# A change to a kernel

A Trainium2 kernel in raw Bass. Each change is traced through the code before it is run; then its result is given, and at the end why.

## The inputs

From the reference program:

~~~python
kernel_name = 'mk_xattn_ffn_d2_seqx_r4_a936d3'
~~~

The reference program's inputs, by name, type and shape:

~~~text
x: float32 [8, 256, 512]
ctx_2048: float32 [8, 256, 512]
mask_Bx1x2048_fk1: float32 [8, 1, 512]
mask_BxSx4224_bf0: bool [8, 256, 1056]
L0_xattn_Wq: float32 [256, 256]
L0_xattn_bq: float32 [256]
L0_xattn_Wk: float32 [256, 256]
L0_xattn_bk: float32 [256]
L0_xattn_Wv: float32 [256, 256]
L0_xattn_bv: float32 [256]
L0_ffn_weight1: bfloat16 [1408, 512]
L0_ffn_weight2: bfloat16 [1408, 512]
L0_ffn_weight3: bfloat16 [512, 1408]
L1_xattn_wq: float32 [512, 512]
L1_xattn_wk: float32 [512, 512]
L1_xattn_wv: float32 [512, 512]
L1_xattn_wo: float32 [512, 512]
L1_ffn_w1: float32 [1408, 512]
L1_ffn_w2: float32 [1408, 512]
L1_ffn_w3: float32 [512, 1408]
~~~

## The kernel

This version passes the check below. Parts that the changes do not touch are left out, as marked.

~~~python
from contextlib import ExitStack
import concourse.bass as bass
from concourse import mybir
F32 = mybir.dt.float32
BF16 = mybir.dt.bfloat16
FP16 = mybir.dt.float16
ALU = mybir.AluOpType
ACT = mybir.ActivationFunctionType
AX = mybir.AxisListType
P = 128
B = 8
S = 256
D = 512
F = 1408
DK = D // P
SK = S // P
FK = F // P
HEADS = 16
HD = S // HEADS
# ... lines 20 to 22 left out
NEG = 1.0e6
Q_PART = [0, 0, 0, 1, 1, 2]
K_PART = [0, 1, 2, 0, 1, 0]
MASK_ROW = len(Q_PART) * HD
MASK_ROWS = 9
MAX_ROW = MASK_ROW + MASK_ROWS
STACK = MAX_ROW + 3
LEVEL = [-1.0, -0.6953125, -0.5234375, -0.39453125, -0.28515625, -0.1845703125, -0.09130859375, 0.0,
         0.07958984375, 0.1611328125, 0.24609375, 0.337890625, 0.44140625, 0.5625, 0.72265625, 1.0]
FROM = [None, -0.84375, -0.60546875, -0.45703125, -0.337890625, -0.234375, -0.1376953125, -0.04541015625,
        0.0400390625, 0.12060546875, 0.2041015625, 0.29296875, 0.390625, 0.50390625, 0.64453125, 0.86328125]
QB = 64
BLOCKS = F * D // QB
BPP = BLOCKS // P
SP_P = 88
ROUND = 1.5 * 2.0 ** 23
XS = 1024.0
HS = 64.0
# ... lines 41 to 50 left out
class Chain:
    def __init__(self, eng, sem, base=0):
        self.eng, self.sem, self.base, self.n = eng, sem, base, 0
    def __call__(self, instruction):
        instruction.then_inc(self.sem, 1)
        self.n += 1
        self.eng.wait_ge(self.sem, self.base + self.n)
def make_tools(nc, ctx):
    def sb(name, shape, dt):
        return ctx.enter_context(nc.sbuf_tensor(name, shape, dt))
    def ps(name, shape, dt=F32):
        return ctx.enter_context(nc.psum_tensor(name, shape, dt))
    def sem(name):
        return ctx.enter_context(nc.semaphore(name))
    return sb, ps, sem
# ... lines 66 to 77 stand in the diff
        pk = sb("super_peak", [SP_P, 3, P], F32)
        ones = sb("ones", [P, P], F32)
        psum_ = sb("peak_sum", [SP_P, 3], F32)
        mean = sb("peak_mean", [SP_P, 3], BF16)
        cen = sb("centred", [SP_P, 3, P], BF16)
        top = sb("centred_peak", [SP_P, 6], F32)
        qf = sb("qf", [SP_P, 6], BF16)
        rq = sb("qf_inv", [SP_P, 6], F32)
# ... lines 86 to 297 stand in the diff
        wq = sb("wq", [P, SK, S], F32)
        wk = sb("wk", [P, SK, S], F32)
        wv = sb("wv", [P, SK, S], F32)
# ... lines 301 to 319 left out
        qf = [sb(f"qf{i}", [P, D], F32) for i in range(2)]
# ... lines 321 to 352 left out
        MISC = {
# ... lines 354 to 383 left out
        block = ctx.enter_context(nc.Block())
# ... lines 385 to 513 left out
                        x = nc.tensor.matmul(pM[0:3 * G, P * tt:P * (tt + 1)], nmp[:, :, :, tt], keep["identb"][:],
                                             start=True, stop=True)
# ... lines 516 to 779 left out
            nc.vector.tensor_scalar(bq4[:], bq[:], 0.25, None, ALU.mult).then_inc(s["bias"], 1)
# ... lines 781 to 812 left out
def dense_block(nc, keep, dram, A, out):
    with ExitStack() as ctx:
        sb, ps, sem = make_tools(nc, ctx)
# ... lines 816 to 824 left out
        xl = sb("xl", [P, DK, S], FP16)
        xt = sb("xt", [P, DK, S], F32)
# ... lines 827 to 839 stand in the diff
        v = [sb(f"v{h}", [P, SK, D], F32) for h in range(2)]
        cn = [sb(f"cn{h}", [P, SK, D], F32) for h in range(2)]
# ... lines 842 to 846 left out
        bias = sb("bias", [P, SK], F32)
        rsum = [sb(f"rsum{h}", [P, SK], F32) for h in range(2)]
        rinv = sb("rinv", [P, SK], F32)
        bank = [ps(f"double{i}", [P, 2, D]) for i in range(4)]
# ... lines 851 to 857 left out
        dve_did = sem("dve_did")
        ln_var = sem("ln_var2")
        ln_rstd = sem("ln_rstd2")
# ... lines 861 to 872 stand in the diff
        JOBS = (ups(0, 0) + [("turn", 0, 1, 0), ("down", 0, 0, 0)] + ups(0, 1)
                + [("turn", 1, 0, 0), ("down", 0, 1, 0), ("k", 1, 0, 0), ("q", 1, 0, 0), ("v", 1, 0, 0), ("turn", 1, 1, 0),
# ... lines 875 to 877 left out
                + ups(2, 0) + [("turn", 2, 1, 0), ("down", 2, 0, 0)] + ups(2, 1)
# ... lines 879 to 889 left out
        def at(n):
# ... lines 891 to 914 left out
        c_src = A["ctx"].rearrange("b (k p) d -> b p k d", p=P)
        ct_src = A["ctxt"].rearrange("b (k p) t -> b p k t", p=P)
# ... lines 917 to 923 stand in the diff
                sp.dma_start(wat[n][:], A[f"a1w{n}t"].rearrange("(k p) e -> p k e", p=P)).then_inc(w_in, 16)
            def contexts(it, h):
                sp.dma_start(cn[h][:], c_src[2 * it + h]).then_inc(c_in[h], 16)
                sp.dma_start(ct[h][:], ct_src[2 * it + h]).then_inc(c_in[h], 16)
            def body(it, last=False):
                for h in range(2):
                    wait(sp, made, made_at(it, find("av", 1, h)) - N)
                    contexts(it, h)
                for h in range(2):
                    sp.wait_ge(dve_did, dve_at(it, find("down", 2, h)) - (last and h == 1))
                    sp.dma_start(o_dst[2 * it + h], x[:, h]).then_inc(x_out[h], 16)
                    sp.wait_ge(x_out[h], 16 * (it + 1))
                    if not last:
                        sp.dma_start(x[:, h], x_src[2 * it + 2 + h]).then_inc(x_in[h], 16)
            body(0)
            with sp.Fori(1, B // 2 - 1) as it:
                body(it)
            body(B // 2 - 1, True)
        @block.tensor
        def _(pe):
            def turned_by(n):
                job = JOBS[n]
# ... lines 946 to 958 left out
            def turn(it, l, h, ps_, ln_no):
# ... lines 960 to 963 left out
                        y = nc.tensor.transpose(ps_[:, k // 2, c:c + P], xn[:, t, P * k:P * (k + 1)], keep["identf"][:])
                return y
            def product(it, job, ps_):
                kind, l, h, i = job
                if kind == "up":
                    if i == 0:
                        pe.wait_ge(dve_did, turn_count("dve", it, l, h))
                    w = keep["f0"] if l == 0 else keep["f1"]
                    f0, m = UPS[i]
                    for e in range(m):
                        for n in range(2):
                            for k in range(DK):
                                for part in (xh, xl):
                                    y = nc.tensor.matmul(ps_[:, e, S * n:S * (n + 1)], w[n][:, k, P * (f0 + e):P * (f0 + e + 1)],
                                                         part[:, k, :], start=(k == 0 and part is xh),
                                                         stop=(k == DK - 1 and part is xl))
# ... lines 980 to 986 stand in the diff
                        for r in range(parts):
                            for t in range(SK):
# ... lines 989 to 1025 left out
                if kind == "av":
                    pe.wait_ge(act_did, act_at(it, find("pt", 1, h)))
# ... lines 1028 to 1034 left out
                pe.wait_ge(act_did, act_at(it, find("av", 1, h)))
                for t in range(SK):
                    for k in range(DK):
# ... lines 1038 to 1052 stand in the diff
                        continue
                    free(it, n)
                    if job[0] == "turn":
# ... lines 1056 to 1065 left out
        def _(act):
            def part(it, n, job, count):
                kind, l, h, i = job
                src = bank[n % 4]
                act.wait_ge(made, count)
                flat = src[:].rearrange("p a b -> p (a b)")
# ... lines 1072 to 1102 left out
        def _(pool):
            nc.gpsimd.memset(halfpow[:], -0.5).then_inc(const, 1)
            pool.wait_ge(const, 1)
            def power(n):
                pool.wait_ge(ln_var, n + 1)
                wait(pool, ln_done, 2 * n)
                nc.gpsimd.tensor_tensor(rstd[:], mv[:, :, 1], halfpow[:], ALU.pow).then_inc(ln_rstd, 1)
            power(0)
            with pool.Fori(1, 3 * B) as n:
                power(n)
        @block.vector
        def _(dve):
            def norm(it, l, h, step):
# ... lines 1116 to 1133 left out
                for k in range(SK):
                    nc.vector.tensor_scalar(xn[:, k, :], x[:, h, k, :], mv[:, k, 0:1], rstd[:, k:k + 1],
                                            ALU.subtract, ALU.mult).then_inc(ln_done, 1)
            def part(it, n, job, count, acount, step):
                kind, l, h, i = job
                src = bank[n % 4]
                flat = src[:].rearrange("p a b -> p (a b)")
                if kind == "turn":
                    dve.wait_ge(act_did, acount)
                    nc.vector.scalar_tensor_tensor(xl[:].rearrange("p k t -> p (k t)"), flat, XS,
                                                   xh[:].rearrange("p k t -> p (k t)"), ALU.mult,
                                                   ALU.subtract).then_inc(dve_did, 1)
                elif kind == "up":
                    f0, m = UPS[i]
                    dve.wait_ge(act_did, acount)
                    a, b_ = src[:, 0:m, 0:S], src[:, 0:m, S:2 * S]
                    if i == 0:
                        o = find("down", l, 1 - h)
                        wait(dve, made, made_at(it, o) if h else made_at(it, o) - N)
# ... lines 1153 to 1162 stand in the diff
                        nc.vector.scalar_tensor_tensor(hid1[:, 1, f0:f0 + m, :], ga[:, 0:m], 0.5 * HS / XS,
                                                       hid1[:, 0, f0:f0 + m, :], ALU.mult,
# ... lines 1165 to 1171 stand in the diff
                elif kind == "s":
                    dve.wait_ge(made, count)
                    step(nc.vector.tensor_reduce(mx[:], src[:], AX.X, ALU.max, negate=True))
                    nc.vector.tensor_scalar(bias[:], mx[:], float(D) ** -0.5, None, ALU.mult).then_inc(dve_did, 1)
                else:
                    dve.wait_ge(made, count)
# ... lines 1178 to 1181 left out
                    y.then_inc(dve_did, 1)
                    dve.wait_ge(dve_did, dve_at(it, n))
# ... lines 1184 to 1208 stand in the diff
            lead = start.n
            def body(it, last=False, base=None):
                step = Chain(dve, chain, base)
                for n, job in enumerate(JOBS):
# ... lines 1213 to 1216 left out
                    kind, l, h, _ = job
                    if kind in ("down", "wo") and l < 2:
                        dve.wait_ge(dve_did, dve_at(it, n))
# ... lines 1220 to 1227 left out
def build(nc, A, out, stop_after=3):
    dram = {
        "peak": nc.dram_tensor("scr_peak", (3, BLOCKS), F32, kind="Internal").ap(),
        "rep": nc.dram_tensor("scr_rep", (3, BLOCKS), BF16, kind="Internal").ap(),
        "rowq": nc.dram_tensor("scr_rowq", (B, MASK_ROWS, D), BF16, kind="Internal").ap(),
        "rowk": nc.dram_tensor("scr_rowk", (B, MASK_ROWS + 3, D), BF16, kind="Internal").ap(),
        "q": nc.dram_tensor("scr_q", (B, 3, S, D), BF16, kind="Internal").ap(),
        "k": nc.dram_tensor("scr_k", (B, 3, S, D), BF16, kind="Internal").ap(),
        "x1": nc.dram_tensor("scr_x1", (B, S, D), F32, kind="Internal").ap(),
    }
    with ExitStack() as ctx:
        sb, ps, sem = make_tools(nc, ctx)
        keep = {
            "identf": sb("identf", [P, P], F32),
            "identb": sb("identb", [P, P], BF16),
            "f0": [sb("f0w1", [P, DK, F], BF16), sb("f0w2", [P, DK, F], BF16), sb("f0w3", [P, FK, D], BF16)],
            "f1": [sb("f1w1", [P, DK, F], BF16), sb("f1w2", [P, DK, F], BF16), sb("f1w3", [P, FK, D], BF16)],
        }
# ... lines 1246 to 1272 left out
    arrays, A = {}, {}
# ... lines 1274 to 1276 left out
        A[name] = nc.dram_tensor(f"in_{name}", a.shape, mybir.dt.from_np(a.dtype), kind="ExternalInput").ap()
# ... lines 1278 to 1281 left out
~~~

## The check

Each version is built for the chip and then run in the instruction-level simulator with its race detector on. The run must end, and the outputs must be finite and agree with the reference within bounds. A version can fail by a data race, a semaphore race, a deadlock, NaN or inf, wrong values, a read of memory that it has not written, or a refusal by the build. The simulator fills memory that was never written with NaN and refuses most reads of bytes that still belong to an earlier tile. The race detector takes semaphore waits and drains, with what follows from them, as order. Queue order serves between TensorE's matmuls and transposes, except in the row-tile case below; on another engine it does not order a compute instruction's write after an earlier compute instruction's read, whatever the distance. It also counts as data races, when nothing orders them, two engines on one PSUM bank and 32-partition quadrant, reads included; two matmuls from different row tiles of one tiling mode into one bank and quadrant; and two Pool instructions in which different Q7 cores both read or both write the same 16 partitions, the cores being counted from each operand's start partition. A wait on an engine's compute instruction covers its earlier compute instructions. Most reads of SBUF or PSUM bytes last written under another tensor's name are refused, padding included.

## Change 1, to the kernel above

~~~diff
--- before.py
+++ after.py
@@ -66,12 +66,25 @@
 def weights_block(nc, keep, dram, A):
     with ExitStack() as ctx:
         sb, ps, sem = make_tools(nc, ctx)
-        wn = [sb(f"w_natural{w}", [P, BPP * QB], BF16) for w in range(3)]
-        sc = sb("w_scaled", [P, BPP * QB], BF16)
-        up = sb("w_upper", [P, BPP * QB], BF16)
-        lo = sb("w_lower", [P, BPP * QB], BF16)
-        tm = sb("w_term", [P, BPP * QB], BF16)
-        wf = sb("w_float", [P, BPP * QB], F32)
+        WIDE = BPP * QB
+        UNIT = WIDE // 4
+        UB = BPP // 4
+        UNITS = 12
+        CHUNKS = ((0, 512), (512, 448), (960, 448))
+        ON_ACT = (2, 4, 7, 9, 12, 14)
+        ON_DVE = tuple(i for i in range(1, 16) if i not in ON_ACT)
+        NA, ND = len(ON_ACT), len(ON_DVE)
+        RING_A, RING_D = 6, 7
+        RISE = [None] + [LEVEL[i] - LEVEL[i - 1] for i in range(1, 16)]
+        OFFSET = LEVEL[0] + sum(RISE[i] for i in ON_ACT) / 2
+        MIX = [("d", 0), ("d", 1), ("a", 0), ("d", 2), ("a", 1), ("d", 3), ("d", 4), ("a", 2), ("d", 5), ("a", 3),
+               ("d", 6), ("a", 4), ("d", 7), ("d", 8), ("a", 5)]
+        wn = [sb(f"w_natural{w}", [P, WIDE], BF16) for w in range(3)]
+        wq = sb("w_quantised", [P, WIDE], BF16)
+        sd = sb("step_dve", [P, RING_D, UNIT], BF16)
+        sa = sb("step_act", [P, RING_A, UNIT], BF16)
+        diag = sb("level_diag", [P, 16, P], BF16)
+        edge = sb("level_edge", [P, NA], F32)
         peak = sb("block_peak", [P, 3, BPP], F32)
         rpeak = sb("block_peak_inv", [P, 3, BPP], F32)
         rep = sb("block_scale", [P, 3, BPP], BF16)
@@ -86,212 +99,358 @@
         qs = sb("q_scaler", [SP_P, 3, P], F32)
         dq = sb("dequantised", [SP_P, 3, P], BF16)
         rp = sb("rep_super", [SP_P, 3, P], BF16)
-        asum = sb("abs_sum", [P, 3], F32)
+        wf = sb("w_float", [P, 4, UNIT], F32)
+        asum = sb("abs_sum", [P, 3, 4], F32)
+        total = sb("abs_total", [P, 3], F32)
         thr = sb("threshold", [P, 3], F32)
         nthr = sb("neg_threshold", [P, 3], F32)
         mk = sb("mask_rows", [B, D], F32)
         mr = sb("mask_rest", [B, D], F32)
         rowq = sb("rows_q", [B, MASK_ROWS, D], BF16)
         rowk = sb("rows_k", [B, MASK_ROWS + 3, D], BF16)
+        acc = [ps(f"level{i}", [P, 3, 512]) for i in range(2)]
         pt = [ps(f"turned{i}", [P, 1024], BF16) for i in range(2)]
-        pm = ps("sums", [P, 512])
         w_in = [sem(f"w_in{w}") for w in range(3)]
-        wf_in = sem("wf_in")
         const_a = sem("const_a")
         const_b = sem("const_b")
+        edge_set = sem("edge_set")
+        diag_set = sem("diag_set")
         chain = sem("chain")
+        chain_p = sem("chain_pool")
         peak_done = sem("peak_done")
-        peak_out = sem("peak_out")
-        peak_in = sem("peak_in")
+        peak_out = [sem(f"peak_out{r}") for r in range(2)]
+        peak_in = [sem(f"peak_in{r}") for r in range(2)]
         sum_done = sem("sum_done")
+        wf_in = [sem(f"wf_in{c}") for c in range(4)]
+        abs_done = sem("abs_done")
+        gamma_pe = sem("gamma_pe")
+        gamma_read = sem("gamma_read")
+        tern = sem("tern")
         mean_pe = sem("mean_pe")
+        mean_read = sem("mean_read")
         rep_done = sem("rep_done")
-        rep_out = sem("rep_out")
-        rep_in = sem("rep_in")
-        scaled = sem("scaled")
-        wq_done = sem("wq_done")
+        rep_out = [sem(f"rep_out{r}") for r in range(2)]
+        rep_in = [sem(f"rep_in{r}") for r in range(2)]
+        clipped = sem("clipped")
+        d_made = sem("d_made")
+        a_made = sem("a_made")
+        d_used = sem("d_used")
+        a_used = sem("a_used")
+        unit_dve = sem("unit_dve")
         turned = sem("turned")
         turned_act = sem("turned_act")
-        turned_dve = sem("turned_dve")
-        abs_done = sem("abs_done")
-        gamma_pe = sem("gamma_pe")
-        tern = sem("tern")
         mask_in = sem("mask_in")
         mask_done = sem("mask_done")
         mask_out = sem("mask_out")
         nat = [A["f0w1"].rearrange("(i p) d -> p i d", p=P), A["f0w2"].rearrange("(i p) d -> p i d", p=P),
                A["f0w3"].rearrange("(i p) d -> p i d", p=P)]
-        tiles = [FK, FK, DK]
         width = [D, D, F]
+        GROUP = [(0, 1), (1, 3)]
         flt = [A["f1w1t"].rearrange("(k p) f -> p k f", p=P), A["f1w2t"].rearrange("(k p) f -> p k f", p=P),
                A["f1w3t"].rearrange("(k p) f -> p k f", p=P)]
+        f1 = [keep["f1"][t][:].rearrange("p k f -> p (k f)") for t in range(3)]
+        ABS_AFTER = {1: 0, 5: 1, 8: 2}
+        TERNARY_AFTER = {2: [(0, 0)], 3: [(0, 1), (0, 2)], 4: [(0, 3)], 6: [(1, 0), (1, 1)], 7: [(1, 2), (1, 3)],
+                         10: [(2, 0), (2, 1)], 11: [(2, 2), (2, 3)]}
+        def runs(c):
+            lo, hi = UNIT * c, UNIT * (c + 1)
+            return 1 + (lo % D > 0) + (hi % D > 0)
         def blocks_of(flat, w):
             return flat[w].rearrange("(i p j) -> p i j", p=P, j=width[w] // QB)
-        jobs = []
+        turns = []
         for w in range(3):
-            for k in range(width[w] // P):
-                for i in range(0, tiles[w], 8):
-                    jobs.append((w, k, i, min(8, tiles[w] - i)))
-        def on_dve(n):
-            return jobs[n][0] == 2 and n % 2 == 1
-        def first_of(w):
-            return [j[0] for j in jobs].index(w)
+            if w < 2:
+                for c0 in range(0, WIDE, 1024):
+                    m = min(1024, WIDE - c0) // P
+                    turns.append(("turn", w, c0, m, 4 * w + (c0 + P * m - 1) // UNIT))
+            else:
+                for i in range(4):
+                    turns.append(("turn", w, UNIT * i, 8, 8 + i))
+                    turns.append(("turn", w, UNIT * i + 1024, 3, 8 + i))
+        side = {u: [t for t in turns if t[4] == u - 2] for u in range(UNITS + 2)}
+        side[1] = [("mean", 0)]
+        side[3] = side[3] + [("mean", 1)]
+        for u, t in ((2, 0), (6, 1), (10, 2)):
+            side[u] = [("gamma", t)] + side[u]
+        sides = [t for u in range(UNITS + 2) for t in side[u]]
+        def turns_to(unit):
+            return sum(t[4] <= unit for t in turns)
+        def target(job):
+            _, w, c0, m, _ = job
+            if w < 2:
+                i = c0 // D
+                return keep["f0"][w][:].rearrange("p k (i c) -> p i k c", c=P)[:, i:i + m // DK, :, :]
+            i, k = c0 // UNIT, c0 % UNIT // P
+            return keep["f0"][2][:, k:k + m, P * i:P * (i + 1)]
+        def turned_view(job, n):
+            flat = pt[n % 2][:, 0:P * job[3]]
+            if job[1] < 2:
+                return flat.rearrange("p (i k c) -> p i k c", k=DK, c=P)
+            return flat.rearrange("p (k c) -> p k c", c=P)
+        def mean_of(n, m):
+            return pt[n % 2][0:SP_P, 0:2 * m].bitcast(F32)
+        def gamma_of(n):
+            return pt[n % 2][:, 0:8].bitcast(F32)
         with nc.Block() as block:
             @block.sync
             def _(sp):
-                sp.dma_start(mk[:], A["mask"].rearrange("b o t -> (b o) t")).then_inc(mask_in, 16)
                 for w in range(3):
                     sp.dma_start(wn[w][:].rearrange("p (i d) -> p i d", d=width[w]), nat[w]).then_inc(w_in[w], 16)
-                for w in range(3):
-                    sp.wait_ge(peak_done, w + 1)
-                    sp.dma_start(blocks_of(dram["peak"], w),
-                                 peak[:, w, :].rearrange("p (i j) -> p i j", j=width[w] // QB)).then_inc(peak_out, 16)
-                sp.wait_ge(peak_out, 48)
-                sp.dma_start(pk[:], dram["peak"].rearrange("w (p j) -> p w j", p=SP_P)).then_inc(peak_in, 16)
-                sp.wait_ge(rep_done, 1)
-                sp.dma_start(dram["rep"].rearrange("w (p j) -> p w j", p=SP_P), rp[:]).then_inc(rep_out, 16)
-                sp.wait_ge(rep_out, 16)
-                for v in range(3):
-                    sp.dma_start(rep[:, v, :].rearrange("p (i j) -> p i j", j=width[v] // QB),
-                                 blocks_of(dram["rep"], v)).then_inc(rep_in, 16)
+                    if w == 0:
+                        sp.dma_start(mk[:], A["mask"].rearrange("b o t -> (b o) t")).then_inc(mask_in, 16)
+                def floats(t):
+                    for c in range(4):
+                        if t:
+                            sp.wait_ge(tern, 4 * (t - 1) + c + 1)
+                        if t < 2:
+                            sp.dma_start(wf[:, c, :], flt[t][:, c, :]).then_inc(wf_in[c], 16)
+                        else:
+                            lo, hi = UNIT * c, UNIT * (c + 1)
+                            a, b = -(-lo // D), hi // D
+                            if lo < a * D:
+                                sp.dma_start(wf[:, c, 0:a * D - lo], flt[t][:, a - 1, lo - (a - 1) * D:D]).then_inc(wf_in[c], 16)
+                            sp.dma_start(wf[:, c, a * D - lo:b * D - lo].rearrange("p (k d) -> p k d", d=D),
+                                         flt[t][:, a:b, :]).then_inc(wf_in[c], 16)
+                            if b * D < hi:
+                                sp.dma_start(wf[:, c, b * D - lo:UNIT], flt[t][:, b, 0:hi - b * D]).then_inc(wf_in[c], 16)
+                floats(0)
+                for r, (v0, v1) in enumerate(GROUP):
+                    for v in range(v0, v1):
+                        sp.wait_ge(peak_done, v + 1)
+                        sp.dma_start(blocks_of(dram["peak"], v),
+                                     peak[:, v, :].rearrange("p (i j) -> p i j", j=width[v] // QB)).then_inc(peak_out[r], 16)
+                    sp.wait_ge(peak_out[r], 16 * (v1 - v0))
+                    sp.dma_start(pk[:, v0:v1, :],
+                                 dram["peak"][v0:v1].rearrange("w (p j) -> p w j", p=SP_P)).then_inc(peak_in[r], 16)
+                    sp.wait_ge(rep_done, r + 1)
+                    sp.dma_start(dram["rep"][v0:v1].rearrange("w (p j) -> p w j", p=SP_P),
+                                 rp[:, v0:v1, :]).then_inc(rep_out[r], 16)
+                    sp.wait_ge(rep_out[r], 16)
+                    for v in range(v0, v1):
+                        sp.dma_start(rep[:, v, :].rearrange("p (i j) -> p i j", j=width[v] // QB),
+                                     blocks_of(dram["rep"], v)).then_inc(rep_in[r], 16)
+                floats(1)
+                floats(2)
                 sp.wait_ge(mask_done, 1)
                 sp.dma_start(dram["rowq"], rowq[:]).then_inc(mask_out, 16)
                 sp.dma_start(dram["rowk"], rowk[:]).then_inc(mask_out, 16)
                 sp.wait_ge(mask_out, 32)
             @block.gpsimd
             def _(pool):
+                nc.gpsimd.memset(keep["identb"][:], 0.0).then_inc(const_a, 1)
                 nc.gpsimd.memset(keep["identf"][:], 0.0).then_inc(const_a, 1)
-                nc.gpsimd.memset(keep["identb"][:], 0.0).then_inc(const_a, 1)
-                nc.gpsimd.memset(ones[:], 1.0).then_inc(const_b, 1)
                 pool.wait_ge(const_a, 2)
-                for t in (keep["identf"], keep["identb"]):
+                for t in (keep["identb"], keep["identf"]):
                     nc.gpsimd.affine_select(out=t[:], in_=t[:], compare_op=ALU.not_equal, fill=1.0, base=0,
                                             pattern=[[-1, P]], channel_multiplier=1).then_inc(const_b, 1)
-            @block.scalar
-            def _(act):
-                def absolute(w):
-                    act.wait_ge(tern, w) if w else None
-                    act.dma_start(wf[:].rearrange("p (k f) -> p k f", k=flt[w].shape[1]), flt[w]).then_inc(wf_in, 16)
-                    act.wait_ge(wf_in, 16 * (w + 1))
-                    nc.scalar.activation(keep["f0"][2][:].rearrange("p f d -> p (f d)"), wf[:], ACT.Abs,
-                                         accum_out=asum[:, w:w + 1]).then_inc(abs_done, 1)
-                absolute(0)
-                for w in range(3):
-                    if w < 2:
-                        absolute(w + 1)
-                    for n, (v, k, i, m) in enumerate(jobs):
-                        if v == w and not on_dve(n):
-                            act.wait_ge(turned, n + 1)
-                            nc.scalar.activation(keep["f0"][w][:, k, P * i:P * (i + m)], pt[n % 2][:, 0:P * m],
-                                                 ACT.Copy).then_inc(turned_act, 1)
-            @block.tensor
-            def _(pe):
-                pe.wait_ge(const_b, 3)
-                def total(w):
-                    pe.wait_ge(abs_done, w + 1)
-                    if w:
-                        pe.wait_ge(scaled, w)
-                    nc.tensor.matmul(pm[:, w:w + 1], ones[:], asum[:, w:w + 1],
-                                     start=True, stop=True).then_inc(gamma_pe, 1)
-                total(0)
-                pe.wait_ge(sum_done, 1)
-                nc.tensor.matmul(pm[0:SP_P, 8:11], ones[0:SP_P, 0:SP_P], psum_[:],
-                                 start=True, stop=True).then_inc(mean_pe, 1)
-                for n, (w, k, i, m) in enumerate(jobs):
-                    if w < 2 and first_of(w) == n:
-                        total(w + 1)
-                    pe.wait_ge(wq_done, w + 1)
-                    if n >= 2:
-                        before = sum(on_dve(o) == on_dve(n - 2) for o in range(n - 1))
-                        pe.wait_ge(turned_dve if on_dve(n - 2) else turned_act, before)
-                    src = lo[:].rearrange("p (i d) -> p i d", d=width[w])
-                    for e in range(m):
-                        last = nc.tensor.transpose(pt[n % 2][:, P * e:P * (e + 1)],
-                                                   src[:, i + e, P * k:P * (k + 1)], keep["identb"][:])
-                    last.then_inc(turned, 1)
-            @block.vector
-            def _(dve):
-                step = Chain(dve, chain)
-                dve.wait_ge(mask_in, 16)
-                nc.vector.memset(rowq[:, 0:3, :], 1.0)
-                step(nc.vector.memset(rowk[:, MASK_ROWS:MASK_ROWS + 3, :], 1.0))
+                for n, i in enumerate(ON_ACT):
+                    nc.gpsimd.memset(edge[:, n:n + 1], abs(FROM[i]) * 2.0 ** -11 - FROM[i]).then_inc(edge_set, 1)
+                nc.gpsimd.memset(ones[:], 1.0).then_inc(const_b, 1)
+                step = Chain(pool, chain_p)
+                def copy(a, src):
+                    return nc.gpsimd.tensor_scalar(a, src, 1.0, 0.0, ALU.mult, ALU.add)
+                nc.gpsimd.memset(rowq[:, 0:3, :], 1.0)
+                step(nc.gpsimd.memset(rowk[:, MASK_ROWS:MASK_ROWS + 3, :], 1.0))
+                pool.wait_ge(mask_in, 16)
                 def parts(src, a, b, c):
-                    step(nc.vector.tensor_copy(a, src))
-                    step(nc.vector.tensor_tensor(mr[:], src, a, ALU.subtract))
-                    step(nc.vector.tensor_copy(b, mr[:]))
-                    step(nc.vector.tensor_tensor(c, mr[:], b, ALU.subtract))
+                    step(copy(a, src))
+                    step(nc.gpsimd.tensor_tensor(mr[:], src, a, ALU.subtract))
+                    step(copy(b, mr[:]))
+                    step(nc.gpsimd.tensor_tensor(c, mr[:], b, ALU.subtract))
                 parts(mk[:], rowk[:, 3, :], rowk[:, 4, :], rowk[:, 5, :])
-                step(nc.vector.tensor_scalar(mk[:], mk[:], -1.0, NEG, ALU.add, ALU.mult))
+                step(nc.gpsimd.tensor_scalar(mk[:], mk[:], -1.0, NEG, ALU.add, ALU.mult))
                 parts(mk[:], rowk[:, 0, :], rowk[:, 1, :], rowk[:, 2, :])
                 for dst, src in ((rowk[:, 6, :], rowk[:, 3, :]), (rowk[:, 7, :], rowk[:, 4, :]),
                                  (rowk[:, 8, :], rowk[:, 3, :]), (rowq[:, 3, :], rowk[:, 0, :]),
                                  (rowq[:, 4, :], rowk[:, 0, :]), (rowq[:, 5, :], rowk[:, 0, :]),
                                  (rowq[:, 6, :], rowk[:, 1, :]), (rowq[:, 7, :], rowk[:, 1, :])):
-                    nc.vector.tensor_copy(dst, src)
-                nc.vector.tensor_copy(rowq[:, 8, :], rowk[:, 2, :]).then_inc(mask_done, 1)
-                for w in range(3):
+                    step(copy(dst, src))
+                copy(rowq[:, 8, :], rowk[:, 2, :]).then_inc(mask_done, 1)
+            @block.scalar
+            def _(act):
+                def take(n):
+                    job = sides[n]
+                    if job[0] != "turn":
+                        return
+                    act.wait_ge(turned, sum(t[0] == "turn" for t in sides[:n + 1]))
+                    nc.scalar.activation(target(job), turned_view(job, n), ACT.Copy).then_inc(turned_act, 1)
+                act.wait_ge(edge_set, NA)
+                taken = 0
+                for u in range(UNITS):
+                    w, q = u // 4, u % 4
+                    act.wait_ge(clipped, u + 1)
+                    for j in range(NA):
+                        n = NA * u + j
+                        if n >= RING_A:
+                            act.wait_ge(a_used, n - RING_A + 1)
+                        nc.scalar.activation(sa[:, n % RING_A, :], wn[w][:, UNIT * q:UNIT * (q + 1)], ACT.Sign,
+                                             bias=edge[:, j:j + 1]).then_inc(a_made, 1)
+                    if u:
+                        for job in side[u - 1]:
+                            take(taken)
+                            taken += 1
+                    if u in ABS_AFTER:
+                        t = ABS_AFTER[u]
+                        for c in range(4):
+                            act.wait_ge(wf_in[c], 32 + 16 * runs(c) if t == 2 else 16 * (t + 1))
+                            nc.scalar.activation(f1[2][:, UNIT * c:UNIT * (c + 1)], wf[:, c, :], ACT.Abs,
+                                                 accum_out=asum[:, t, c:c + 1]).then_inc(abs_done, 1)
+                while taken < len(sides):
+                    take(taken)
+                    taken += 1
+            @block.tensor
+            def _(pe):
+                pe.wait_ge(const_b, 3)
+                done = 0
+                def side_job(u, n):
+                    job = sides[n]
+                    if n >= 2:
+                        old = sides[n - 2]
+                        upto = [t[0] for t in sides[:n - 1]]
+                        pe.wait_ge({"turn": turned_act, "mean": mean_read, "gamma": gamma_read}[old[0]], upto.count(old[0]))
+                    if job[0] == "gamma":
+                        pe.wait_ge(abs_done, 4 * (job[1] + 1))
+                        nc.tensor.matmul(gamma_of(n), ones[:], asum[:, job[1], :], start=True, stop=True).then_inc(gamma_pe, 1)
+                        return
+                    if job[0] == "mean":
+                        v0, v1 = GROUP[job[1]]
+                        pe.wait_ge(sum_done, job[1] + 1)
+                        nc.tensor.matmul(mean_of(n, v1 - v0), ones[0:SP_P, 0:SP_P], psum_[:, v0:v1],
+                                         start=True, stop=True).then_inc(mean_pe, 1)
+                        return
+                    _, w, c0, m, unit = job
+                    pe.wait_ge(unit_dve, unit + 1)
+                    for e in range(m):
+                        last = nc.tensor.transpose(pt[n % 2][:, P * e:P * (e + 1)],
+                                                   wq[:, c0 + P * e:c0 + P * (e + 1)], keep["identb"][:])
+                    last.then_inc(turned, 1)
+                pe.wait_ge(diag_set, 1)
+                for u in range(UNITS):
+                    if u >= 2:
+                        pe.wait_ge(unit_dve, u - 1)
+                    for at, (eng, j) in enumerate(MIX):
+                        if eng == "d":
+                            n = ND * u + j
+                            pe.wait_ge(d_made, n + 1)
+                            tile, used, level = sd[:, n % RING_D, :], d_used, ON_DVE[j]
+                        else:
+                            n = NA * u + j
+                            pe.wait_ge(a_made, n + 1)
+                            tile, used, level = sa[:, n % RING_A, :], a_used, ON_ACT[j]
+                        for c, (c0, m) in enumerate(CHUNKS):
+                            x = nc.tensor.matmul(acc[u % 2][:, c, 0:m], diag[:, level, :], tile[:, c0:c0 + m],
+                                                 start=(at == 0), stop=(at == len(MIX) - 1))
+                        x.then_inc(used, 1)
+                        if at in (5, 10, 13) and len(side[u]) > (5, 10, 13).index(at):
+                            side_job(u, done)
+                            done += 1
+                for u in (UNITS, UNITS + 1):
+                    for _ in side[u]:
+                        side_job(u, done)
+                        done += 1
+            @block.vector
+            def _(dve):
+                step = Chain(dve, chain)
+                dve.wait_ge(const_b, 1)
+                for i in range(1, 16):
+                    x = nc.vector.tensor_scalar(diag[:, i, :], keep["identb"][:],
+                                                RISE[i] / 2 if i in ON_ACT else RISE[i], None, ALU.mult)
+                x.then_inc(diag_set, 1)
+                def peaks(w):
                     dve.wait_ge(w_in[w], 16)
                     nc.vector.tensor_reduce(peak[:, w, :], wn[w][:].rearrange("p (n e) -> p n e", e=QB), AX.X, ALU.max,
                                             apply_absolute_value=True).then_inc(peak_done, 1)
-                def ternary(w):
-                    dve.wait_ge(gamma_pe, w + 1)
-                    step(nc.vector.tensor_scalar(thr[:, w:w + 1], pm[:, w:w + 1], 0.5 / (F * D), 0.5e-8,
-                                                 ALU.mult, ALU.add))
-                    step(nc.vector.tensor_scalar(nthr[:, w:w + 1], thr[:, w:w + 1], -1.0, None, ALU.mult))
-                    step(nc.vector.tensor_scalar(tm[:], wf[:], nthr[:, w:w + 1], None, ALU.is_lt))
-                    nc.vector.scalar_tensor_tensor(keep["f1"][w][:].rearrange("p k f -> p (k f)"), wf[:],
-                                                   thr[:, w:w + 1], tm[:], ALU.is_gt, ALU.subtract).then_inc(tern, 1)
-                    dve.wait_ge(tern, w + 1)
-                ternary(0)
-                dve.wait_ge(peak_in, 16)
-                step(nc.vector.reciprocal(rpeak[:], peak[:]))
-                nc.vector.tensor_reduce(psum_[:], pk[:], AX.X, ALU.add).then_inc(sum_done, 1)
-                dve.wait_ge(mean_pe, 1)
-                step(nc.vector.tensor_scalar(mean[:], pm[0:SP_P, 8:11], 1.0 / BLOCKS, None, ALU.mult))
-                mean_b = mean[:].unsqueeze(2).broadcast_to([SP_P, 3, P])
-                step(nc.vector.tensor_tensor(cen[:], pk[:], mean_b, ALU.subtract))
-                cen6 = cen[:].rearrange("p w (s j) -> p (w s) j", j=QB)
-                step(nc.vector.tensor_reduce(top[:], cen6, AX.X, ALU.max, apply_absolute_value=True))
-                step(nc.vector.reciprocal(rq[:], top[:]))
-                step(nc.vector.tensor_scalar(qf[:], rq[:], 128.0, None, ALU.mult))
-                qs6 = qs[:].rearrange("p w (s j) -> p (w s) j", j=QB)
-                dq6 = dq[:].rearrange("p w (s j) -> p (w s) j", j=QB)
-                step(nc.vector.tensor_tensor(dq6, cen6, qf[:].unsqueeze(2).broadcast_to([SP_P, 6, QB]), ALU.mult))
-                step(nc.vector.tensor_scalar(qs[:], dq[:], ROUND, ROUND, ALU.add, ALU.subtract))
-                step(nc.vector.tensor_scalar(qs[:], qs[:], -128.0, 127.0, ALU.max, ALU.min))
-                step(nc.vector.tensor_copy(top[:], qf[:]))
-                step(nc.vector.reciprocal(rq[:], top[:]))
-                step(nc.vector.tensor_tensor(dq6, qs6, rq[:].unsqueeze(2).broadcast_to([SP_P, 6, QB]), ALU.mult))
-                nc.vector.tensor_tensor(rp[:], dq[:], mean_b, ALU.add).then_inc(rep_done, 1)
-                for w in range(3):
-                    by = rpeak[:, w, :].unsqueeze(2).broadcast_to([P, BPP, QB])
-                    nc.vector.tensor_tensor(sc[:].rearrange("p (n e) -> p n e", e=QB),
-                                            wn[w][:].rearrange("p (n e) -> p n e", e=QB), by, ALU.mult).then_inc(scaled, 1)
-                    dve.wait_ge(scaled, w + 1)
-                    step(nc.vector.tensor_scalar(sc[:], sc[:], -1.0, None, ALU.max))
-                    step(nc.vector.tensor_scalar(up[:], sc[:], FROM[8], LEVEL[8], ALU.is_ge, ALU.mult))
-                    for i in range(9, 16):
-                        step(nc.vector.tensor_scalar(tm[:], sc[:], FROM[i], LEVEL[i], ALU.is_ge, ALU.mult))
-                        step(nc.vector.tensor_tensor(up[:], up[:], tm[:], ALU.max))
-                    if w:
-                        dve.wait_ge(turned, first_of(w))
-                    step(nc.vector.tensor_scalar(lo[:], sc[:], FROM[1], LEVEL[0], ALU.is_lt, ALU.mult))
-                    for i in range(1, 7):
-                        step(nc.vector.tensor_scalar(tm[:], sc[:], FROM[i + 1], LEVEL[i], ALU.is_lt, ALU.mult))
-                        step(nc.vector.tensor_tensor(lo[:], lo[:], tm[:], ALU.min))
-                    step(nc.vector.tensor_tensor(up[:], up[:], lo[:], ALU.add))
-                    dve.wait_ge(rep_in, 48)
-                    by = rep[:, w, :].unsqueeze(2).broadcast_to([P, BPP, QB])
-                    nc.vector.tensor_tensor(lo[:].rearrange("p (n e) -> p n e", e=QB),
-                                            up[:].rearrange("p (n e) -> p n e", e=QB), by, ALU.mult).then_inc(wq_done, 1)
-                    if w < 2:
-                        ternary(w + 1)
-                    for n, (v, k, i, m) in enumerate(jobs):
-                        if v == w and on_dve(n):
-                            dve.wait_ge(turned, n + 1)
-                            nc.vector.tensor_copy(keep["f0"][w][:, k, P * i:P * (i + m)],
-                                                  pt[n % 2][:, 0:P * m]).then_inc(turned_dve, 1)
-                dve.wait_ge(turned_dve, sum(map(on_dve, range(len(jobs)))))
+                    dve.wait_ge(peak_done, w + 1)
+                    step(nc.vector.reciprocal(rpeak[:, w, :], peak[:, w, :]))
+                def prepare(u):
+                    w, q = u // 4, u % 4
+                    part = wn[w][:, UNIT * q:UNIT * (q + 1)]
+                    by = rpeak[:, w, UB * q:UB * (q + 1)].unsqueeze(2).broadcast_to([P, UB, QB])
+                    step(nc.vector.tensor_tensor(part.rearrange("p (n e) -> p n e", e=QB),
+                                                 part.rearrange("p (n e) -> p n e", e=QB), by, ALU.mult))
+                    nc.vector.tensor_scalar(part, part, -1.0, None, ALU.max).then_inc(clipped, 1)
+                    dve.wait_ge(clipped, u + 1)
+                def steps(u):
+                    w, q = u // 4, u % 4
+                    for j in range(ND):
+                        n = ND * u + j
+                        if n >= RING_D:
+                            dve.wait_ge(d_used, n - RING_D + 1)
+                        nc.vector.tensor_scalar(sd[:, n % RING_D, :], wn[w][:, UNIT * q:UNIT * (q + 1)],
+                                                FROM[ON_DVE[j]], None, ALU.is_ge).then_inc(d_made, 1)
+                def scalers(r):
+                    v0, v1 = GROUP[r]
+                    n = v1 - v0
+                    dve.wait_ge(peak_in[r], 16)
+                    nc.vector.tensor_reduce(psum_[:, v0:v1], pk[:, v0:v1, :], AX.X, ALU.add).then_inc(sum_done, 1)
+                    dve.wait_ge(mean_pe, r + 1)
+                    at = sides.index(("mean", r))
+                    nc.vector.tensor_scalar(mean[:, v0:v1], mean_of(at, n), 1.0 / BLOCKS, None,
+                                            ALU.mult).then_inc(mean_read, 1)
+                    dve.wait_ge(mean_read, r + 1)
+                    mean_b = mean[:, v0:v1].unsqueeze(2).broadcast_to([SP_P, n, P])
+                    step(nc.vector.tensor_tensor(cen[:, v0:v1, :], pk[:, v0:v1, :], mean_b, ALU.subtract))
+                    two = slice(2 * v0, 2 * v1)
+                    cen6 = cen[:, v0:v1, :].rearrange("p w (s j) -> p (w s) j", j=QB)
+                    qs6 = qs[:, v0:v1, :].rearrange("p w (s j) -> p (w s) j", j=QB)
+                    dq6 = dq[:, v0:v1, :].rearrange("p w (s j) -> p (w s) j", j=QB)
+                    step(nc.vector.tensor_reduce(top[:, two], cen6, AX.X, ALU.max, apply_absolute_value=True))
+                    step(nc.vector.reciprocal(rq[:, two], top[:, two]))
+                    step(nc.vector.tensor_scalar(qf[:, two], rq[:, two], 128.0, None, ALU.mult))
+                    step(nc.vector.tensor_tensor(dq6, cen6, qf[:, two].unsqueeze(2).broadcast_to([SP_P, 2 * n, QB]), ALU.mult))
+                    step(nc.vector.tensor_scalar(qs[:, v0:v1, :], dq[:, v0:v1, :], ROUND, ROUND, ALU.add, ALU.subtract))
+                    step(nc.vector.tensor_scalar(qs[:, v0:v1, :], qs[:, v0:v1, :], -128.0, 127.0, ALU.max, ALU.min))
+                    step(nc.vector.tensor_copy(top[:, two], qf[:, two]))
+                    step(nc.vector.reciprocal(rq[:, two], top[:, two]))
+                    step(nc.vector.tensor_tensor(dq6, qs6, rq[:, two].unsqueeze(2).broadcast_to([SP_P, 2 * n, QB]), ALU.mult))
+                    nc.vector.tensor_tensor(rp[:, v0:v1, :], dq[:, v0:v1, :], mean_b, ALU.add).then_inc(rep_done, 1)
+                def dequantise(u):
+                    w, q = u // 4, u % 4
+                    dve.wait_ge(a_used, NA * (u + 1))
+                    dve.wait_ge(rep_in[min(w, 1)], 16 if w == 0 else 32)
+                    if u >= 4:
+                        dve.wait_ge(turned, turns_to(u - 4))
+                    a = acc[u % 2]
+                    by = rep[:, w, UB * q:UB * (q + 1)]
+                    out = wq[:, UNIT * q:UNIT * (q + 1)]
+                    nc.vector.scalar_tensor_tensor(out[:, 0:512].rearrange("p (n e) -> p n e", e=QB),
+                                                   a[:, 0, :].rearrange("p (n e) -> p n e", e=QB), OFFSET,
+                                                   by[:, 0:8].unsqueeze(2).broadcast_to([P, 8, QB]), ALU.add, ALU.mult)
+                    nc.vector.scalar_tensor_tensor(out[:, 512:1408].rearrange("p (a n e) -> p a n e", a=2, e=QB),
+                                                   a[:, 1:3, 0:448].rearrange("p a (n e) -> p a n e", e=QB), OFFSET,
+                                                   by[:, 8:22].rearrange("p (a n) -> p a n", a=2).unsqueeze(3)
+                                                   .broadcast_to([P, 2, 7, QB]), ALU.add, ALU.mult).then_inc(unit_dve, 1)
+                def ternary(t, c):
+                    if c == 0:
+                        dve.wait_ge(gamma_pe, t + 1)
+                        nc.vector.tensor_reduce(total[:, t:t + 1], gamma_of(sides.index(("gamma", t))), AX.X,
+                                                ALU.add).then_inc(gamma_read, 1)
+                        dve.wait_ge(gamma_read, t + 1)
+                        step(nc.vector.tensor_scalar(thr[:, t:t + 1], total[:, t:t + 1], 0.5 / (F * D), 0.5e-8,
+                                                     ALU.mult, ALU.add))
+                        step(nc.vector.tensor_scalar(nthr[:, t:t + 1], thr[:, t:t + 1], -1.0, None, ALU.mult))
+                    out = f1[t][:, UNIT * c:UNIT * (c + 1)]
+                    step(nc.vector.tensor_scalar(out, wf[:, c, :], nthr[:, t:t + 1], None, ALU.is_lt))
+                    nc.vector.scalar_tensor_tensor(out, wf[:, c, :], thr[:, t:t + 1], out, ALU.is_gt,
+                                                   ALU.subtract).then_inc(tern, 1)
+                peaks(0)
+                for u in range(UNITS):
+                    if u >= 2:
+                        dequantise(u - 2)
+                    if u == 4:
+                        scalers(1)
+                    prepare(u)
+                    steps(u)
+                    if u == 1:
+                        scalers(0)
+                        peaks(1)
+                    if u == 2:
+                        peaks(2)
+                    for t, c in TERNARY_AFTER.get(u, []):
+                        ternary(t, c)
+                dequantise(UNITS - 2)
+                dequantise(UNITS - 1)
+                dve.wait_ge(unit_dve, UNITS)
 def head_attention_block(nc, keep, dram, A):
     with ExitStack() as ctx:
         sb, ps, sem = make_tools(nc, ctx)
@@ -827,13 +986,7 @@
         th = sb("th", [P, 2, S], F32)
         ga = sb("gate", [P, 2, S], F32)
         hv = sb("hv", [P, 2, S], F32)
-        hid0 = sb("hid0", [P, 2, FK, S], FP16)
-        rep_rows = sb("rep_rows", [SP_P, 2, P], BF16)
-        rep_top = sb("rep_top", [SP_P, 2], F32)
-        rep_two = sb("rep_two", [1, 2], F32)
-        hid_one = sb("hid_one", [1, 1], F32)
-        one_row = sb("one_row", [1, P], F32)
-        hid_scale = sb("hid_scale", [P, 2], F32)
+        hid0 = sb("hid0", [P, 3, FK, S], BF16)
         hid1 = sb("hid1", [P, 2, FK, S], FP16)
         qt = sb("qt", [P, DK, S], F32)
         kt = sb("kt", [P, DK, S], F32)
@@ -861,12 +1014,6 @@
         ln_done = sem("ln_done2")
         chain = sem("dve_chain")
         chain_a = sem("act_chain")
-        rep_in = sem("rep_in2")
-        rep_peaked = sem("rep_peaked")
-        rep_turned = sem("rep_turned")
-        scale_one = sem("scale_one")
-        scale_all = sem("scale_all")
-        scale_done = sem("scale_done")
         UPS = [(f, min(2, FK - f)) for f in range(0, FK, 2)]
         def ups(l, h):
             return [("up", l, h, n) for n in range(len(UPS))]
@@ -917,7 +1064,6 @@
         block = ctx.enter_context(nc.Block())
         @block.sync
         def _(sp):
-            sp.dma_start(rep_rows[:], dram["rep"][0:2].rearrange("w (p j) -> p w j", p=SP_P)).then_inc(rep_in, 16)
             for h in range(2):
                 sp.dma_start(x[:, h], x_src[h]).then_inc(x_in[h], 16)
             for n in ("q", "k", "v", "o"):
@@ -980,7 +1126,7 @@
                     return y
                 if kind == "down":
                     w = (keep["f0"] if l == 0 else keep["f1"])[2]
-                    hid, parts = (hid0, 2) if l == 0 else (hid1, 2)
+                    hid, parts = (hid0, 3) if l == 0 else (hid1, 2)
                     for f in range(FK):
                         if f % 2 == 0:
                             pe.wait_ge(dve_did, dve_at(it, find("up", l, h, f // 2)))
@@ -1038,15 +1184,7 @@
                         y = nc.tensor.matmul(ps_[:, t, :], oT[:, k, P * t:P * (t + 1)], wat["o"][:, k, :],
                                              start=(k == 0), stop=(k == DK - 1))
                 return y
-            pe.wait_ge(rep_peaked, 1)
-            for w in range(2):
-                y = nc.tensor.matmul(bank[3][0:1, 0, P * w:P * w + SP_P], rep_top[:, w:w + 1],
-                                     keep["identf"][0:SP_P, 0:SP_P], start=True, stop=True)
-            y.then_inc(rep_turned, 1)
-            pe.wait_ge(scale_one, 1)
-            nc.tensor.matmul(bank[3][:, 1, 0:1], one_row[:], hid_one[:], start=True, stop=True).then_inc(scale_all, 1)
             turn(0, 0, 0, bank[(N - 2) % 4], 2).then_inc(made, 1)
-            pe.wait_ge(scale_done, 1)
             def body(it, last=False):
                 for n, job in enumerate(JOBS):
                     if last and job == ("turn", 0, 0, 0):
@@ -1153,10 +1291,11 @@
                     if l == 0:
                         step(nc.vector.scalar_tensor_tensor(ga[:, 0:m], th[:, 0:m], 1.0, a, ALU.add, ALU.mult))
                         step(nc.vector.tensor_tensor(hv[:, 0:m], ga[:, 0:m], b_, ALU.mult))
-                        step(nc.vector.tensor_scalar(hid0[:, 0, f0:f0 + m, :], hv[:, 0:m], hid_scale[:, 0:1], None, ALU.mult))
-                        nc.vector.scalar_tensor_tensor(hid0[:, 1, f0:f0 + m, :], hv[:, 0:m], hid_scale[:, 0:1],
-                                                       hid0[:, 0, f0:f0 + m, :], ALU.mult,
-                                                       ALU.subtract).then_inc(dve_did, 1)
+                        step(nc.vector.tensor_copy(hid0[:, 0, f0:f0 + m, :], hv[:, 0:m]))
+                        step(nc.vector.tensor_tensor(ga[:, 0:m], hv[:, 0:m], hid0[:, 0, f0:f0 + m, :], ALU.subtract))
+                        step(nc.vector.tensor_copy(hid0[:, 1, f0:f0 + m, :], ga[:, 0:m]))
+                        nc.vector.tensor_tensor(hid0[:, 2, f0:f0 + m, :], ga[:, 0:m], hid0[:, 1, f0:f0 + m, :],
+                                                ALU.subtract).then_inc(dve_did, 1)
                     else:
                         step(nc.vector.scalar_tensor_tensor(ga[:, 0:m], th[:, 0:m], 1.0, b_, ALU.add, ALU.mult))
                         step(nc.vector.tensor_scalar(hid1[:, 0, f0:f0 + m, :], ga[:, 0:m], 0.5 * HS / XS, None, ALU.mult))
@@ -1165,7 +1304,7 @@
                                                        ALU.subtract).then_inc(dve_did, 1)
                 elif kind == "down":
                     dve.wait_ge(made, count)
-                    s_ = hid_scale[:, 1:2] if l == 0 else 1.0 / HS
+                    s_ = 0.5 / (XS * XS) if l == 0 else 1.0 / HS
                     nc.vector.scalar_tensor_tensor(x[:, h].rearrange("p a b -> p (a b)"), flat, s_,
                                                    x[:, h].rearrange("p a b -> p (a b)"), ALU.mult,
                                                    ALU.add).then_inc(dve_did, 1)
@@ -1184,25 +1323,6 @@
             carry = Carrier(nc.vector, vjunk)
             start = Chain(dve, chain)
             start(nc.vector.memset(vjunk[:], 0.0))
-            start(nc.vector.memset(one_row[:], 1.0))
-            dve.wait_ge(rep_in, 16)
-            nc.vector.tensor_reduce(rep_top[:], rep_rows[:], AX.X, ALU.max,
-                                    apply_absolute_value=True).then_inc(rep_peaked, 1)
-            dve.wait_ge(rep_turned, 1)
-            turned = bank[3][0:1, 0, 0:2 * P].rearrange("p (w j) -> p w j", w=2)
-            start(nc.vector.tensor_reduce(rep_two[:], turned[:, :, 0:SP_P], AX.X, ALU.max))
-            start(nc.vector.tensor_tensor(hid_one[:], rep_two[:, 0:1], rep_two[:, 1:2], ALU.mult))
-            start(nc.vector.tensor_scalar(hid_one[:], hid_one[:], 1.0e-30, None, ALU.max))
-            start(nc.vector.reciprocal(hid_one[:], hid_one[:]))
-            bits = hid_one[:].bitcast(mybir.dt.int32)
-            start(nc.vector.tensor_scalar(bits, bits, 0x7F800000, None, ALU.bitwise_and))
-            nc.vector.tensor_scalar(hid_one[:], hid_one[:], 2.0 ** 14 / (2.0 * (XS * D) ** 2), None,
-                                    ALU.mult).then_inc(scale_one, 1)
-            dve.wait_ge(scale_all, 1)
-            start(nc.vector.tensor_copy(hid_scale[:, 0:1], bank[3][:, 1, 0:1]))
-            start(nc.vector.reciprocal(hid_scale[:, 1:2], hid_scale[:, 0:1]))
-            nc.vector.tensor_scalar(hid_scale[:, 1:2], hid_scale[:, 1:2], 0.5 / (XS * XS), None,
-                                    ALU.mult).then_inc(scale_done, 1)
             norm(0, 0, 0, start)
             part(0, N - 2, JOBS[N - 2], 1, 1, start)
             norm(0, 0, 1, start)
~~~

### Trace

1. Inventory, in diff order.
 - Hunk 1 (`weights_block` tensors): `sc`, `up`, `lo` and `tm` go. `wq`, rings `sd` (7) and `sa` (6), `diag` and `edge` come.
 - Hunk 2: `wf` is now 4 units, `asum` is [P,3,4], PSUM is `acc` plus `pt`, and there are many new semaphores. The bodies of all five engines are rewritten.
 - Hunks 3 to 5: `hid0` becomes three BF16 parts; the `rep_*`/`hid_scale` tensors, semaphores and load go.
 - Hunk 6: `parts` is 3.
 - Hunks 7 to 10: the scale prologue on PE and DVE is removed, the layer-0 split gets one more instruction, and `s_` is a constant.

2. Space. WIDE=88·64=5632, UNIT=1408, UB=22.
 - `keep` is 512+256+6·11264=68352 B.
 - The block: `wn` 33792, `wq` 11264, `sd` 19712, `sa` 16896, `diag` 4096, `edge` 24, peaks and `rep` 2640, `pk` 1536, `ones` 512, small ones 78, `cen` 768, `qs`/`dq`/`rp` 3072, `wf` 22528, sums 84, `mk`/`mr` 4096, rows 21504. Sum 142602.
 - Together 210954 B against about 212,800, so about 1,850 B are left. Padding about a dozen odd-sized tensors costs a few hundred at most. It fits on the printed allocations.
 - PSUM: 2·3+2=8 banks, exactly full.
 - The dense block grows by 5632 less about 1052 B. Its total cannot be formed, since lines are left out.

3. Do the steps sum to the old levels? `RISE` values are 39/128, 11/64, 33/256, 7/64, 103/1024, 191/2048, 187/2048, 163/2048, 167/2048, 87/1024, 47/512, 53/512, 31/256, 41/256, 71/256. All have 8 significant bits or fewer, so BF16 `diag` is exact. For ±1 tiles, rise/2·sign plus `OFFSET` gives rise·step. At x equal to `FROM[i]`, the edge leaves |FROM|·2^-11 above zero, less than the BF16 gap to the value below. The values agree, and `MIX` holds d0–d8 and a0–a5, 15 in all.

4. Rings. The DVE write n waits `d_used` ≥ n-6, which is the use of n-7, the slot's last holder. The ACT write n waits `a_used` ≥ n-5, the use of n-6. PE waits `d_made`/`a_made` ≥ n+1. Trip 0 has no wait, and n=7 waits 1. The last ACT n=71 waits 66. Exact.

5. `acc`: PE at u≥2 waits `unit_dve` ≥ u-1, so unit u-2 was read; at u=2 that is 1. `dequantise` waits `a_used` 6(u+1), whose last increment sits on MIX position 14 and covers earlier matmuls. DVE and PE are then on different three-bank sets. Chunks 512, 448 and 448 each stay within one bank. Operand shapes: 8·64, and 2·7·64 against `by[:, 8:22]`=14 scales; one PSUM input each.

6. Side jobs. Turns of w=0 end in units 0,1,2,2,3,3, and w=1 the same shifted by 4; w=2 has two per unit. `sides` is: 0 mean0, 1 gamma0, 2 turn, 3 turn, 4 mean1, 5–8 turns, 9 gamma1, 10–15 turns, 16 gamma2, 17–24 turns. u=10 has three jobs and there are three places. Each job n waits the read of n-2 by its own kind's count: n=4 waits `turned_act` 1; n=9 waits 5; n=18 waits `gamma_read` 3. ACT's `taken` and DVE's `sides.index` name the same bank.

7. Question: does `dequantise(4)`, which overwrites wq 0..1407, race turn c0=1024, whose columns 1024..1407 belong to unit 0 although it is numbered unit 1? `turns_to(0)` is 1 and does not cover it. That turn is issued by PE in u=3, however, before unit 4's matmuls. `dve.wait_ge(a_used, NA * (u + 1))` with 30 covers earlier PE instructions; matmuls complete in program order. Ordered. Unit 8 over unit 4 likewise, through 54.

8. Deadlock.
 - u=1: PE stops after position 5 on `sum_done` 1. DVE's last step n=17 needs `d_used` 11, reached at position 1, so `scalers(0)` is reached. SP has only unblocked loads before the peak store.
 - u=3: mean1 at position 10 waits `sum_done` 2, from `scalers(1)` after `dequantise(2)`, which needs `a_used` 18. Its n-2 read comes after ACT's unit-3 signs, which need `a_used` 18 at most.
 - gamma0 (u=2) waits `abs_done` 4 from ACT after u=1. gamma1 waits 8: `wf_in` comes from `tern` 1..4, whose last is (0,3) at DVE u=4. SP reaches `floats(1)` after `rep_done` 2 at u=4. gamma2 waits 12, with `tern` 8 from u=7 and ACT after u=8. No cycle.

9. `floats(2)` pieces: c=0 has 1024+384, c=1 has 128+1024+256, c=2 has 256+1024+128, c=3 has 384+1024. `runs` gives 2,3,3,2, matching 32+16·runs. DVE's read of `wf` follows `gamma_pe`, then `abs_done`, then `wf_in`. The Abs scratch in `f1[2]` is rewritten only after gamma 2. Abs rewrites between t are ordered through `tern`.

10. Transposed layouts. For w<2, (i k c) in PSUM matches `target`'s p i k c. For w=2, k is 0 or 8 with m 8 or 3. All 11 tiles are covered. FP32 `gamma_of`/`mean_of` views are bitcasts of the same `pt` tensor, written with `start=True`.

11. Scaler groups: `peak_out[r]` 16 and 32, `peak_in[r]` one DMA each, `rep_in` 16 and 32. Each wait is the full count. Slices of `top`, `qf`, `dq` are disjoint between groups; dependent DVE steps all pass the chain or `mean_read`.

12. Pool: every dependent instruction of the mask rows goes through `chain_p`. All operands start at partition 0, in SBUF. `const_b` ≥ 1 is met by the first select, identb's. `ones` completes as the third. `edge_set` 6 covers all edges.

13. Dense block. `hid0` reuse keeps the `made` wait at i == 0. Question: the last layer-0 instruction now reads `ga`, which the next up writes first; is there an order? DVE waits `act_did` for the next `th`, and `th` is a single buffer that ACT may refill only after DVE has read it. The ACT lines are left out, so the signal used is not visible. The pieces of `hid0` are made in chained steps. `lead = start.n` absorbs the shorter prologue; the base per iteration is in lines left out. The removed `rep_*` waits guarded only removed buffers and bank 3. `s_` = 0.5/XS² undoes the unscaled `hv`, and BF16 has the range.

14. Weighing: no certain fault was found. The riskiest access is the overwrite of `wq` in `dequantise(4)`, closed by `dve.wait_ge(a_used, NA * (u + 1))`. Remaining risks are the tight SBUF total and the chain base and `ga` order in unseen lines. The forecast is a pass.

Verdict before the run: it passes the check (chance of passing: 82 in 100).

### Result

The version passed the check. It also gave the right result on a Trainium2 chip.

## Why change 1 passed

A near version deadlocked:

~~~text
DeadlockException: Deadlock detected!
simulate(): machine quiescent with 12 timeline(s) still parked — deadlock:
  Core 0: DVE waits for PE, PE waits for ACT, ACT waits for DVE.
  The program has branches, so an instruction said to be still to come may never run.
  Core 0: DVE is stuck at I-1698 (TensorReduce, kernel.py:426): gamma_pe (Sem120) is 2 and must be >= 3. PE I-1187 (Matmult, kernel.py:313) would add 1, but comes 1 instruction after I-1186, where PE is stuck.
[cut]
~~~

From that version to this one:

~~~diff
--- before.py
+++ after.py
@@ -172,5 +172,5 @@
         side[3] = side[3] + [("mean", 1)]
         for u, t in ((2, 0), (6, 1), (10, 2)):
-            side[u] = side[u] + [("gamma", t)]
+            side[u] = [("gamma", t)] + side[u]
         sides = [t for u in range(UNITS + 2) for t in side[u]]
         def turns_to(unit):
~~~

The weakest place is unit 10, the only unit with both a gamma and two turns. `side[u] = [("gamma", t)] + side[u]` makes `("gamma", 2)` side job 16. Its bank was last used by job 14, a turn from `side[9]`, so PE waits for `turned_act` 11. ACT takes that turn after the signs of unit 10. Those signs need `clipped` 11, from `prepare(10)`, which DVE issues before `ternary(2, 0)`. The two later turns are jobs 17 and 18; job 18 waits for `gamma_read` 3, which `ternary(2, 0)` itself gives.

In the near version gamma came last, as job 18, behind turns 16 and 17. It needed `turned_act` 13, ACT's copy of job 16. ACT takes `side[10]` only after the signs of unit 11, which need `clipped` 12 from `prepare(11)`. DVE issues that after `ternary(2, 0)`, where it was stuck with `gamma_pe` at 2. This is the message's ring: DVE, PE, ACT. The message does not name PE's wait one instruction before the Matmult; it is likely this `turned_act` wait.

Units 2 and 6 have one turn each, so either order works there. The deciding rule comes from the code: a two-bank ring's reuse wait must not need work queued behind the waiting consumer.

The trace in hindsight. The forecast was right. Step 6 comes nearest: it recounts `sides` correctly with "16 gamma2" and the reuse waits for jobs 4, 9 and 18, but not job 16's `turned_act` 11. Step 8 says "gamma2 waits 12" for `abs_done` and ends "No cycle" without following that bank wait, the one that decides between the two versions. Its conclusion holds. Step 14 ranks the `wq` overwrite as riskiest, which step 7 closes soundly, and passes over the gamma order.

One statement is false, without effect on the verdict: step 1 says that the layer-0 split gets one more instruction, but the diff replaces two instructions with four, so it gets two more. Step 13 (`ga` order, chain base) rested on left-out lines, and step 2 left the dense block's total open; the pass settles these for the check, and the chip run gave the right result.

To carry over. When side jobs share a two-bank PSUM ring, take each job's bank-reuse wait, find where the reading engine releases that bank, and check that this release does not need work which the job's own consumer issues only afterwards; test the unit with the most side jobs.
